# Giving the first batch's query projection its own SBUF tile, used by the ScalarE relu and by the TensorE numerator product

A Trainium2 kernel in raw Bass, reviewed for correctness before it was run.

## The reference

~~~python
import numpy as np
import jax
import jax.numpy as jnp
def _softmax(x, axis=-1):
    return jax.nn.softmax(x, axis=axis)
def _gelu(x):
    return jax.nn.gelu(x, approximate=True)
def _silu(x):
    return jax.nn.silu(x)
def _sigmoid(x):
    return jax.nn.sigmoid(x)
def _layernorm(x, axis=-1, eps=1e-05):
    m = jnp.mean(x, axis=axis, keepdims=True)
    v = jnp.var(x, axis=axis, keepdims=True)
    return (x - m) / jnp.sqrt(v + eps)
def _scatter_add(tgt, idx, src, axis=0):
    return tgt.at[idx].add(src)
def _segment_sum(src, seg, n):
    return jax.ops.segment_sum(src, seg, n)
kernel_name = 'mk_seq_postln_d1_jaxref_r4_d13f98'
def setup_inputs(seed: int=0):
    np.random.seed(seed)
    _w = jnp.asarray
    def _L0_attn_setup():
        import jax, jax.numpy as jnp
        import numpy as np
        NUM_HEADS = 32
        EPS = 1e-15
        key = jax.random.key(seed)
        k1, k2, k3, k4 = jax.random.split(key, 4)
        B, N, C = (8, 1024, 256)
        x = jax.random.normal(k1, (B, N, C), dtype=jnp.float32)
        qkv_weight = jax.random.normal(k2, (3 * C, C), dtype=jnp.float32) * C ** (-0.5)
        proj_weight = jax.random.normal(k3, (C, C), dtype=jnp.float32) * C ** (-0.5)
        proj_bias = jax.random.normal(k4, (C,), dtype=jnp.float32) * 0.01
        return {'x': x, 'qkv_weight': qkv_weight, 'proj_weight': proj_weight, 'proj_bias': proj_bias}
    _L0_attn_in = _L0_attn_setup()
    def _L0_ffn_setup():
        import jax, jax.numpy as jnp
        import numpy as np
        DIM = 256
        HIDDEN = 768
        SCALE = 1.0 / 127.0
        def _dequant(w_int, dtype):
            return w_int.astype(dtype) * jnp.asarray(SCALE, dtype)
        key = jax.random.key(seed)
        k_x, k_g, k_u, k_d = jax.random.split(key, 4)
        x = jax.random.normal(k_x, (4, 512, DIM), dtype=jnp.float32)
        w_gate = jax.random.randint(k_g, (HIDDEN, DIM), -127, 128, dtype=jnp.int32)
        w_up = jax.random.randint(k_u, (HIDDEN, DIM), -127, 128, dtype=jnp.int32)
        w_down = jax.random.randint(k_d, (DIM, HIDDEN), -127, 128, dtype=jnp.int32)
        return {'x': x, 'w_gate': w_gate, 'w_up': w_up, 'w_down': w_down}
    _L0_ffn_in = _L0_ffn_setup()
    _d = {'L0_attn_x': _L0_attn_in['x'], 'L0_attn_qkv_weight': _L0_attn_in['qkv_weight'], 'L0_attn_proj_weight': _L0_attn_in['proj_weight'], 'L0_attn_proj_bias': _L0_attn_in['proj_bias'], 'L0_ffn_w_gate': _L0_ffn_in['w_gate'], 'L0_ffn_w_up': _L0_ffn_in['w_up'], 'L0_ffn_w_down': _L0_ffn_in['w_down']}
    _x0 = _d['L0_attn_x']
    _d['L0_attn_x'] = jax.random.normal(jax.random.fold_in(jax.random.key(seed), 1), (16, 512, 256), dtype=_x0.dtype)
    del _x0
    return _d
def reference(L0_attn_x, L0_attn_qkv_weight, L0_attn_proj_weight, L0_attn_proj_bias, L0_ffn_w_gate, L0_ffn_w_up, L0_ffn_w_down):
    def _L0_attn_ref(x, qkv_weight, proj_weight, proj_bias):
        import jax, jax.numpy as jnp
        import numpy as np
        NUM_HEADS = 32
        EPS = 1e-15
        B, N, C = x.shape
        H = NUM_HEADS
        D = C // H
        qkv = jax.nn.relu(jnp.einsum('bnc,oc->bno', x, qkv_weight))
        qkv = qkv.reshape(B, N, 3, H, D)
        q, k, v = (qkv[:, :, 0], qkv[:, :, 1], qkv[:, :, 2])
        v_pad = jnp.concatenate([v, jnp.ones((B, N, H, 1), dtype=v.dtype)], axis=-1)
        vk = jnp.einsum('bnhe,bnhd->bhed', v_pad.astype(jnp.float32), k.astype(jnp.float32))
        vk_q = jnp.einsum('bhed,bnhd->bnhe', vk, q.astype(jnp.float32))
        proj_input = (vk_q[..., :D] / (vk_q[..., D:] + EPS)).astype(qkv.dtype)
        proj_input = proj_input.reshape(B, N, C)
        y = jnp.einsum('bnc,oc->bno', proj_input, proj_weight) + proj_bias
        return y
    def _L0_ffn_ref(x, w_gate, w_up, w_down):
        import jax, jax.numpy as jnp
        import numpy as np
        DIM = 256
        HIDDEN = 768
        SCALE = 1.0 / 127.0
        def _dequant(w_int, dtype):
            return w_int.astype(dtype) * jnp.asarray(SCALE, dtype)
        wg = _dequant(w_gate, x.dtype)
        wu = _dequant(w_up, x.dtype)
        wd = _dequant(w_down, x.dtype)
        gate = jnp.einsum('bsd,hd->bsh', x, wg)
        up = jnp.einsum('bsd,hd->bsh', x, wu)
        h = jax.nn.silu(gate) * up
        return jnp.einsum('bsh,dh->bsd', h, wd)
    x = L0_attn_x
    x = _layernorm(x + _L0_attn_ref(x, L0_attn_qkv_weight, L0_attn_proj_weight, L0_attn_proj_bias), axis=-1)
    x = _layernorm(x + _L0_ffn_ref(x, L0_ffn_w_gate, L0_ffn_w_up, L0_ffn_w_down), axis=-1)
    return x
_drawn_inputs = setup_inputs
def setup_inputs(seed=0):
    import zlib
    import numpy as np
    out = dict(_drawn_inputs(seed))
    spreads = {}
    factors = {'L0_attn_proj_bias': 4.639}
    for name, (base, spread) in spreads.items():
        noise = np.random.default_rng([zlib.crc32(name.encode()), seed]).standard_normal(out[name].shape)
        drawn = base * np.exp(spread * noise) if base else spread * noise
        out[name] = jnp.asarray(drawn.astype(out[name].dtype))
    for name, factor in factors.items():
        out[name] = (out[name] * factor).astype(out[name].dtype)
    return out
~~~

## The kernel before

This version failed with a data race:

~~~text
RaceCondition: Single-core race (core 0)
WRITE(qT) without proper synchronization with prior op READ(qT) which is PE instruction #57, but this WRITE is only synchronized with PE instructions through #50.
Prior Instruction I-725 :  PE Matmult wait:S[q_ok1]>=1 out=[dt.float32@abcd_ps_set:[[2048, 128], [1, 144]]] in=[dt.float32@vk_set:[[288, 128], [1, 144]], dt.float32@qT_set:[[1024, 128], [1, 128]]] start_tensor_calc=True stop_tensor_calc=True tile_size=(128, 128) tile_position=(0, 0) 
Current Instruction I-197 : ACT Activation wait:S[q_mm0]>=2 out=[dt.float32@qT_set:[[1024, 128], [1, 512]]] in=[dt.float32@gate_ps0_set:[[512, 128], [1, 512]], 0, 1, 0] func=ActivationFunctionType.Relu  update:S[q_ok0]++1
~~~

~~~python
from contextlib import ExitStack
import numpy as np
import concourse.bass as bass
from concourse import mybir
FP32 = mybir.dt.float32
FP32R = mybir.dt.float32r
INT32 = mybir.dt.int32
ALU = mybir.AluOpType
ACT = mybir.ActivationFunctionType
AX = mybir.AxisListType
P = 128
NB, TB = 16, 512
C = 256
HEADS, HD = 32, 8
HID = 768
KC = C // P
HH = HEADS // KC
NT = TB // P
NH = HID // P
BANK = 512
VW = P + 2
NW = P + HH
DEN_EPS = 1e-15
LN_EPS = 1e-5
WSCALE = float(np.float32(1.0 / 127.0))
class Stage:
    def __init__(self, sem, step=1):
        self.sem, self.step = sem, step
    def done(self, instruction):
        return instruction.then_inc(self.sem, self.step)
    def wait(self, engine, b):
        if not isinstance(b, int) or b >= 0:
            engine.wait_ge(self.sem, (b + 1) * self.step)
def build(nc, x, xT, q_w, kv_w, proj_w, bias, gate_w, up_w, down_w, shape_consts, out):
    ctx = ExitStack()
    with ctx:
        def sb(name, shape, dt=FP32):
            return ctx.enter_context(nc.sbuf_tensor(name, shape, dt))
        def stage(name, step=1):
            return Stage(ctx.enter_context(nc.semaphore(name)), step)
        def stages(name, n):
            return [stage(f"{name}{k}") for k in range(n)]
        consts = sb("consts", [P, 2 * P + HH])
        ident = consts[:, 0:P]
        hblock = consts[:, P:2 * P]
        hcol = consts[:, 2 * P:]
        bias_sb = sb("bias_sb", [P, C])
        ones_col = sb("ones_col", [P, 1])
        wq_raw, wkv_raw = sb("wq_raw", [P, KC, C]), sb("wkv_raw", [P, KC, 2 * C])
        wp_raw = sb("wp_raw", [P, KC, C])
        wg_raw = sb("wg_raw", [P, KC, HID], INT32)
        wu_raw = sb("wu_raw", [P, KC, HID], INT32)
        wd_raw = sb("wd_raw", [P, NH, C], INT32)
        wq_hi, wq_lo = sb("wq_hi", [P, KC, C], FP32R), sb("wq_lo", [P, KC, C], FP32R)
        wkv_hi, wkv_lo = sb("wkv_hi", [P, KC, 2 * C], FP32R), sb("wkv_lo", [P, KC, 2 * C], FP32R)
        wp_hi, wp_lo = sb("wp_hi", [P, KC, C], FP32R), sb("wp_lo", [P, KC, C], FP32R)
        wg_hi, wg_lo = sb("wg_hi", [P, KC, HID], FP32R), sb("wg_lo", [P, KC, HID], FP32R)
        wu_hi, wu_lo = sb("wu_hi", [P, KC, HID], FP32R), sb("wu_lo", [P, KC, HID], FP32R)
        wd_hi, wd_lo = sb("wd_hi", [P, NH, C], FP32R), sb("wd_lo", [P, NH, C], FP32R)
        lo_squares = sb("lo_squares", [P, 3])
        lo_junk = sb("lo_junk", [P, KC * HID])
        lo_flag = sb("lo_flag", [1, 1])
        xT_raw = sb("xT_raw", [P, KC, TB])
        xT_hi, xT_lo = sb("xT_hi", [P, KC, TB], FP32R), sb("xT_lo", [P, KC, TB], FP32R)
        x_raw = sb("x_raw", [P, NT * C])
        xb = sb("xb", [P, NT * C])
        qT = sb("qT", [P, KC, TB])
        kv = sb("kv", [P, NT, 2 * KC, VW])
        vk = sb("vk", [P, KC, NW])
        den = sb("den", [P, NT, HEADS])
        rden = sb("rden", [P, NT, HEADS])
        att = sb("att", [P, NT, C])
        attT_hi, attT_lo = sb("attT_hi", [P, KC, TB], FP32R), sb("attT_lo", [P, KC, TB], FP32R)
        r1 = sb("r1", [P, NT, C])
        st1, mv1 = sb("st1", [P, NT, 6]), sb("mv1", [P, NT, 2])
        ve1, rstd1 = sb("ve1", [P, NT]), sb("rstd1", [P, NT])
        x1, x1_last = sb("x1", [P, NT, C]), sb("x1_last", [P, NT, C])
        x1T_hi, x1T_lo = sb("x1T_hi", [P, KC, TB], FP32R), sb("x1T_lo", [P, KC, TB], FP32R)
        silu = sb("silu", [P, 2, TB])
        h = sb("h", [P, NH, TB])
        h_hi, h_lo = sb("h_hi", [P, NH, TB], FP32R), sb("h_lo", [P, NH, TB], FP32R)
        r2 = sb("r2", [P, NT, C])
        st2, mv2 = sb("st2", [P, NT, 6]), sb("mv2", [P, NT, 2])
        ve2, rstd2 = sb("ve2", [P, NT]), sb("rstd2", [P, NT])
        out_sb, out_last = sb("out_sb", [P, NT, C]), sb("out_last", [P, NT, C])
        minus_half, ln_eps = sb("minus_half", [P, NT]), sb("ln_eps", [P, NT])
        gate_ps = [ctx.enter_context(nc.psum_tensor(f"gate_ps{n}", [P, BANK], FP32)) for n in range(2)]
        up_ps = [ctx.enter_context(nc.psum_tensor(f"up_ps{n}", [P, BANK], FP32)) for n in range(2)]
        abcd = ctx.enter_context(nc.psum_tensor("abcd_ps", [P, 4, BANK], FP32))
        A, B, CC, D = (abcd[:, n, :] for n in range(4))
        num_ps = abcd[:, :, 0:KC * NW].rearrange("p t (k n) -> p t k n", k=KC)
        wq_in, wkv_in, wp_in, wg_in, wu_in, wd_in = (stage(f"{n}_in", 16) for n in ("wq", "wkv", "wp", "wg", "wu", "wd"))
        consts_in, bias_in = stage("consts_in", 16), stage("bias_in", 16)
        wq_hi_ok, wq_lo_ok, wkv_hi_ok, wkv_lo_ok = (stage(f"{n}_ok") for n in ("wq_hi", "wq_lo", "wkv_hi", "wkv_lo"))
        w_hi_ok, wp_lo_ok, ffn_lo_ok = stage("w_hi_ok"), stage("wp_lo_ok"), stages("ffn_lo_ok", 3)
        squares_ok, flag_mm, flag_ok = stages("squares_ok", 3), stage("flag_mm"), stage("flag_ok")
        ones_ok, pool_consts_ok = stage("ones_ok"), stage("pool_consts_ok")
        xT_in, x_in, stored = stage("xT_in", 16), stage("x_in", 16), stage("stored", 16)
        xT_hi_ok, xT_lo_ok, xb_ok = stage("xT_hi_ok"), stage("xT_lo_ok"), stage("xb_ok")
        q_mm, q_ok = stages("q_mm", KC), stages("q_ok", KC)
        kv_mm, kv_ok = stages("kv_mm", NT), stages("kv_ok", NT)
        vk_mm, ksum_ok, vk_ok = stage("vk_mm"), stage("ksum_ok"), stage("vk_ok")
        num_mm, den_ok, rden_ok, att_ok = stage("num_mm"), stage("den_ok"), stage("rden_ok"), stage("att_ok")
        attT_mm, attT_hi_ok, attT_lo_ok = stages("attT_mm", KC), stages("attT_hi_ok", KC), stages("attT_lo_ok", KC)
        proj_mm, r1_ok = stages("proj_mm", 2), stages("r1_ok", 2)
        st1_ok, mv1_ok, ve1_ok, rstd1_ok, x1_ok = (stage(f"{n}_ok") for n in ("st1", "mv1", "ve1", "rstd1", "x1"))
        x1T_mm, x1T_hi_ok, x1T_lo_ok = stages("x1T_mm", KC), stages("x1T_hi_ok", KC), stages("x1T_lo_ok", KC)
        gate_mm, up_mm = stages("gate_mm", NH), stages("up_mm", NH)
        silu_ok, h_ok = stages("silu_ok", NH), stages("h_ok", NH)
        h_hi_ok, h_lo_ok = stages("h_hi_ok", NH), stages("h_lo_ok", NH)
        down_mm, r2_ok = stages("down_mm", 2), stages("r2_ok", 2)
        st2_ok, mv2_ok, ve2_ok, rstd2_ok, out_ok = (stage(f"{n}_ok") for n in ("st2", "mv2", "ve2", "rstd2", "out"))
        st2_pair, mv2_pair, ve2_pair = stages("st2_pair", 2), stages("mv2_pair", 2), stages("ve2_pair", 2)
        rstd2_pair, out_pair = stages("rstd2_pair", 2), stages("out_pair", 2)
        def f32(tile):
            return tile.bitcast(FP32)
        block = ctx.enter_context(nc.Block())
        @block.sync
        def _(sp):
            def load_xT(b):
                xT_lo_ok.wait(sp, b - 1)
                xT_in.done(sp.dma_start(xT_raw[:], xT[b]))
            def step(n):
                any_n = not isinstance(n, int)
                if any_n or n + 1 < NB:
                    load_xT(n + 1)
                if any_n or n >= 2:
                    out_ok.wait(sp, n - 2)
                    stored.done(sp.dma_start(out[n - 2], out_sb[:].rearrange("p t c -> p (t c)")))
                    stored.wait(sp, n - 2)
                if any_n or n < NB:
                    xb_ok.wait(sp, n - 1)
                    x_in.done(sp.dma_start(x_raw[:], x[n]))
            load_xT(0)
            wq_in.done(sp.dma_start(wq_raw[:], q_w))
            wkv_in.done(sp.dma_start(wkv_raw[:], kv_w))
            consts_in.done(sp.dma_start(consts[:], shape_consts))
            x_in.done(sp.dma_start(x_raw[:], x[0]))
            bias_in.done(sp.dma_start(bias_sb[:], bias.partition_broadcast(P)))
            wp_in.done(sp.dma_start(wp_raw[:], proj_w))
            load_xT(1)
            wg_in.done(sp.dma_start(wg_raw[:], gate_w))
            wu_in.done(sp.dma_start(wu_raw[:], up_w))
            wd_in.done(sp.dma_start(wd_raw[:], down_w))
            step(1)
            with sp.Fori(2, NB - 1) as n:
                step(n)
            step(NB - 1)
            step(NB)
            for n in range(2):
                out_pair[n].wait(sp, 0)
                halves = slice(n * 2 * C, (n + 1) * 2 * C)
                stored.done(sp.dma_start(out[NB - 1][:, halves],
                                         out_last[:, 2 * n:2 * n + 2, :].rearrange("p t c -> p (t c)")))
            sp.wait_ge(stored.sem, 16 * (NB + 1))
        @block.gpsimd
        def _(pool):
            nc.gpsimd.memset(ln_eps[:], LN_EPS)
            pool_consts_ok.done(nc.gpsimd.memset(minus_half[:], -0.5))
            def rstd(b, mv, mv_ok, ve, ve_ok, rs, rs_ok, tiles=slice(0, NT)):
                mv_ok.wait(pool, b)
                ve_ok.done(nc.gpsimd.tensor_tensor(ve[:, tiles], mv[:, tiles, 1], ln_eps[:, tiles], ALU.add))
                ve_ok.wait(pool, b)
                rs_ok.done(nc.gpsimd.tensor_tensor(rs[:, tiles], ve[:, tiles], minus_half[:, tiles], ALU.pow))
            def rstd_1(b):
                rstd(b, mv1, mv1_ok, ve1, ve1_ok, rstd1, rstd1_ok)
            def rstd_2(b):
                rstd(b, mv2, mv2_ok, ve2, ve2_ok, rstd2, rstd2_ok)
            def xT_lo_of(b):
                xT_hi_ok.wait(pool, b)
                xT_lo_ok.done(nc.gpsimd.tensor_tensor(xT_lo[:], xT_raw[:], f32(xT_hi[:]), ALU.subtract))
            def xb_of(b):
                x_in.wait(pool, b)
                r1_ok[1].wait(pool, b - 1)
                xb_ok.done(nc.gpsimd.tensor_tensor(
                    xb[:].rearrange("p (t c) -> p t c", t=NT), x_raw[:].rearrange("p (t c) -> p t c", t=NT),
                    bias_sb[:].unsqueeze(1).to_broadcast([P, NT, C]), ALU.add))
            wq_hi_ok.wait(pool, 0)
            wq_lo_ok.done(nc.gpsimd.tensor_tensor(wq_lo[:], wq_raw[:], f32(wq_hi[:]), ALU.subtract))
            pool_consts_ok.wait(pool, 0)
            bias_in.wait(pool, 0)
            xb_of(0)
            rstd_1(0)
            with pool.Fori(1, NB - 1) as i:
                xT_lo_of(i + 1)
                xb_of(i)
                rstd_1(i)
                rstd_2(i - 1)
            xb_of(NB - 1)
            rstd_1(NB - 1)
            rstd_2(NB - 2)
            for n in range(2):
                rstd(0, mv2, mv2_pair[n], ve2, ve2_pair[n], rstd2, rstd2_pair[n], slice(2 * n, 2 * n + 2))
        @block.scalar
        def _(act):
            def relu(dst, src, ok):
                ok.done(nc.scalar.activation(dst, src, ACT.Relu))
            def rounded(dst, src, ok):
                ok.done(nc.scalar.activation(dst, src, ACT.Copy))
            def silu_of(b, *blocks):
                for j in blocks:
                    gate_mm[j].wait(act, b)
                    silu_ok[j].done(nc.scalar.activation(silu[:, j % 2, :], gate_ps[j % 2][:], ACT.Silu, scale=WSCALE))
            def h_hi_of(b, *blocks):
                for j in blocks:
                    h_ok[j].wait(act, b)
                    rounded(h_hi[:, j, :], h[:, j, :], h_hi_ok[j])
            def xT_hi_of(b):
                xT_in.wait(act, b)
                kv_mm[NT - 1].wait(act, b - 1)
                rounded(xT_hi[:], xT_raw[:], xT_hi_ok)
            def q_relu(b, banks=(CC, D)):
                for k in range(KC):
                    q_mm[k].wait(act, b)
                    relu(qT[:, k, :], banks[k], q_ok[k])
            def kv_relu(t, b, bank):
                kv_mm[t].wait(act, b)
                relu(kv[:, t, :, 0:P], bank.rearrange("p (n c) -> p n c", c=P), kv_ok[t])
            def T_hi_of(b, T_mm, T_hi, T_hi_ok, banks):
                for k in range(KC):
                    T_mm[k].wait(act, b)
                    rounded(T_hi[:, k, :], banks[k], T_hi_ok[k])
            def attT_hi_of(b):
                T_hi_of(b, attT_mm, attT_hi, attT_hi_ok, (A, B))
            def x1T_hi_of(b):
                T_hi_of(b, x1T_mm, x1T_hi, x1T_hi_ok, (CC, D))
            nc.scalar.preload_act_table(ACT.Silu)
            wq_in.wait(act, 0)
            rounded(wq_hi[:], wq_raw[:], wq_hi_ok)
            wkv_in.wait(act, 0)
            rounded(wkv_hi[:], wkv_raw[:], wkv_hi_ok)
            q_relu(0)
            for t in range(NT):
                kv_relu(t, 0, (A, B)[t % 2])
            xT_hi_of(1)
            q_relu(1, (gate_ps[0][:], gate_ps[1][:]))
            kv_relu(0, 1, up_ps[0][:])
            kv_relu(1, 1, up_ps[1][:])
            attT_hi_of(0)
            kv_relu(2, 1, gate_ps[0][:])
            kv_relu(3, 1, gate_ps[1][:])
            for n, lo in enumerate((wg_lo, wu_lo, wd_lo)):
                ffn_lo_ok[n].wait(act, 0)
                if n:
                    squares_ok[n - 1].wait(act, 0)
                squares_ok[n].done(nc.scalar.activation(
                    lo_junk[:], f32(lo[:]).rearrange("p a b -> p (a b)"), ACT.Square, accum_out=lo_squares[:, n:n + 1]))
            x1T_hi_of(0)
            def step(i, qkv=True):
                silu_of(i - 1, 0)
                if qkv:
                    xT_hi_of(i + 1)
                h_hi_of(i - 1, 0)
                silu_of(i - 1, 1)
                h_hi_of(i - 1, 1)
                silu_of(i - 1, 2, 3)
                h_hi_of(i - 1, 2, 3)
                attT_hi_of(i)
                silu_of(i - 1, 4, 5)
                h_hi_of(i - 1, 4, 5)
                if qkv:
                    q_relu(i + 1)
                    kv_relu(0, i + 1, A)
                    kv_relu(1, i + 1, B)
                x1T_hi_of(i)
                if qkv:
                    kv_relu(2, i + 1, A)
                    kv_relu(3, i + 1, B)
            with act.Fori(1, NB - 1) as i:
                step(i)
            step(NB - 1, qkv=False)
            silu_of(NB - 1, 0)
            for j in range(NH):
                if j + 1 < NH:
                    silu_of(NB - 1, j + 1)
                h_hi_of(NB - 1, j)
        @block.vector
        def _(dve):
            def rounded(hi, raw, ok, n=0):
                ok.done(nc.vector.tensor_copy(hi, raw))
                ok.wait(dve, n)
            def minus_hi(lo, raw, hi):
                return nc.vector.tensor_tensor(lo, raw, f32(hi), ALU.subtract)
            def h_of(b, *blocks):
                for j in blocks:
                    silu_ok[j].wait(dve, b)
                    up_mm[j].wait(dve, b)
                    h_ok[j].done(nc.vector.scalar_tensor_tensor(
                        out=h[:, j, :], in0=up_ps[j % 2][:], scalar=WSCALE, in1=silu[:, j % 2, :],
                        op0=ALU.mult, op1=ALU.mult))
            def h_lo_of(b, *blocks):
                for j in blocks:
                    h_hi_ok[j].wait(dve, b)
                    h_lo_ok[j].done(minus_hi(h_lo[:, j, :], h[:, j, :], h_hi[:, j, :]))
            def xT_lo_of(b):
                xT_hi_ok.wait(dve, b)
                xT_lo_ok.done(minus_hi(xT_lo[:], xT_raw[:], xT_hi[:]))
            def vk_of(b):
                vk_mm.wait(dve, b)
                vkv = A[:, 0:KC * VW].rearrange("p (k n) -> p k n", k=KC)
                nc.vector.tensor_tensor(vk[:, :, 0:P], vkv[:, :, 0:P],
                                        hblock.unsqueeze(1).to_broadcast([P, KC, P]), ALU.mult)
                vk_ok.done(nc.vector.tensor_tensor(vk[:, :, P:NW], vkv[:, :, P:P + 1].to_broadcast([P, KC, HH]),
                                                   hcol.unsqueeze(1).to_broadcast([P, KC, HH]), ALU.mult))
            def att_of(b):
                num_mm.wait(dve, b)
                den_ok.done(nc.vector.tensor_scalar(
                    den[:].rearrange("p t (k n) -> p t k n", k=KC), num_ps[:, :, :, P:NW], DEN_EPS, None, ALU.add))
                den_ok.wait(dve, b)
                rden_ok.done(nc.vector.reciprocal(rden[:], den[:]))
                rden_ok.wait(dve, b)
                for t in range(NT):
                    last = nc.vector.tensor_tensor(
                        att[:, t, :].rearrange("p (k n e) -> p k n e", k=KC, e=HD),
                        num_ps[:, t, :, 0:P].rearrange("p k (n e) -> p k n e", e=HD),
                        rden[:, t, :].rearrange("p (k n) -> p k n", k=KC).unsqueeze(3).to_broadcast([P, KC, HH, HD]),
                        ALU.mult)
                att_ok.done(last)
            def T_lo_of(b, T_hi_ok, T_lo_ok, T_hi, T_lo, banks):
                for k in range(KC):
                    T_hi_ok[k].wait(dve, b)
                    T_lo_ok[k].done(minus_hi(T_lo[:, k, :], banks[k], T_hi[:, k, :]))
            def attT_lo_of(b):
                T_lo_of(b, attT_hi_ok, attT_lo_ok, attT_hi, attT_lo, (A, B))
            def x1T_lo_of(b):
                T_lo_of(b, x1T_hi_ok, x1T_lo_ok, x1T_hi, x1T_lo, (CC, D))
            def pair(tile, n):
                return tile[:, 2 * n:2 * n + 2, :].rearrange("p t c -> p (t c)")
            def stats(st, r, n, ok=None):
                for t in (2 * n, 2 * n + 1):
                    last = nc.vector.bn_stats(st[:, t, :], r[:, t, :])
                if ok:
                    ok.done(last)
            def aggregated(st, mv, ok, tiles=range(NT)):
                for t in tiles:
                    last = nc.vector.bn_aggr(mv[:, t, :], st[:, t, :])
                ok.done(last)
            def r1_of(b):
                xb_ok.wait(dve, b)
                for n in range(2):
                    proj_mm[n].wait(dve, b)
                    r1_ok[n].done(nc.vector.tensor_tensor(pair(r1, n), (CC, D)[n],
                                                          xb[:, n * 2 * C:(n + 1) * 2 * C], ALU.add))
                    r1_ok[n].wait(dve, b)
                    stats(st1, r1, n, st1_ok if n else None)
            def r2_add(b, n, x1_of_b):
                down_mm[n].wait(dve, b)
                r2_ok[n].done(nc.vector.scalar_tensor_tensor(
                    out=pair(r2, n), in0=(A, B)[n], scalar=WSCALE, in1=pair(x1_of_b, n), op0=ALU.mult, op1=ALU.add))
            def normed(dst, r, mv, rs, ok, tiles=range(NT)):
                for t in tiles:
                    last = nc.vector.tensor_scalar(dst[:, t, :], r[:, t, :], mv[:, t, 0:1], rs[:, t:t + 1],
                                                   ALU.subtract, ALU.mult)
                ok.done(last)
            def x1_of(b, dst):
                rstd1_ok.wait(dve, b)
                normed(dst, r1, mv1, rstd1, x1_ok)
            def out_of(b):
                rstd2_ok.wait(dve, b)
                normed(out_sb, r2, mv2, rstd2, out_ok)
            xT_in.wait(dve, 0)
            xT_hi_ok.done(nc.vector.tensor_copy(xT_hi[:], xT_raw[:]))
            xT_lo_of(0)
            wkv_hi_ok.wait(dve, 0)
            wkv_lo_ok.done(minus_hi(wkv_lo[:], wkv_raw[:], wkv_hi[:]))
            nc.vector.memset(kv[:, :, :, P:VW], 1.0)
            ones_ok.done(nc.vector.memset(ones_col[:], 1.0))
            wp_in.wait(dve, 0)
            rounded(wp_hi[:], wp_raw[:], w_hi_ok, 0)
            wp_lo_ok.done(minus_hi(wp_lo[:], wp_raw[:], wp_hi[:]))
            wg_in.wait(dve, 0)
            rounded(wg_hi[:], wg_raw[:], w_hi_ok, 1)
            ffn_lo_ok[0].done(minus_hi(wg_lo[:], wg_raw[:], wg_hi[:]))
            xT_lo_of(1)
            consts_in.wait(dve, 0)
            vk_of(0)
            wu_in.wait(dve, 0)
            rounded(wu_hi[:], wu_raw[:], w_hi_ok, 2)
            ffn_lo_ok[1].done(minus_hi(wu_lo[:], wu_raw[:], wu_hi[:]))
            att_of(0)
            attT_lo_of(0)
            wd_in.wait(dve, 0)
            rounded(wd_hi[:], wd_raw[:], w_hi_ok, 3)
            ffn_lo_ok[2].done(minus_hi(wd_lo[:], wd_raw[:], wd_hi[:]))
            r1_of(0)
            st1_ok.wait(dve, 0)
            aggregated(st1, mv1, mv1_ok)
            x1_of(0, x1)
            flag_mm.wait(dve, 0)
            flag_ok.done(nc.vector.reduce_sum(lo_flag[:], up_ps[0][0:1, 0:3], AX.X))
            x1T_lo_of(0)
            with dve.Fori(1, NB - 1) as i:
                h_of(i - 1, 0)
                h_lo_of(i - 1, 0)
                vk_of(i)
                h_of(i - 1, 1)
                h_lo_of(i - 1, 1)
                att_of(i)
                h_of(i - 1, 2, 3)
                h_lo_of(i - 1, 2, 3)
                attT_lo_of(i)
                h_of(i - 1, 4, 5)
                h_lo_of(i - 1, 4, 5)
                r1_of(i)
                st1_ok.wait(dve, i)
                r2_add(i - 1, 0, x1)
                aggregated(st1, mv1, mv1_ok)
                r2_ok[0].wait(dve, i - 1)
                stats(st2, r2, 0)
                r2_add(i - 1, 1, x1)
                r2_ok[1].wait(dve, i - 1)
                stats(st2, r2, 1, st2_ok)
                st2_ok.wait(dve, i - 1)
                x1_of(i, x1)
                aggregated(st2, mv2, mv2_ok)
                out_of(i - 1)
                x1T_lo_of(i)
            i = NB - 1
            h_of(i - 1, 0)
            h_lo_of(i - 1, 0)
            vk_of(i)
            h_of(i - 1, 1)
            h_lo_of(i - 1, 1)
            att_of(i)
            h_of(i - 1, 2, 3)
            h_lo_of(i - 1, 2, 3)
            attT_lo_of(i)
            h_of(i - 1, 4, 5)
            h_lo_of(i - 1, 4, 5)
            r1_of(i)
            st1_ok.wait(dve, i)
            aggregated(st1, mv1, mv1_ok)
            x1_of(i, x1_last)
            r2_add(i - 1, 0, x1)
            x1T_lo_of(i)
            r2_ok[0].wait(dve, i - 1)
            stats(st2, r2, 0)
            r2_add(i - 1, 1, x1)
            r2_ok[1].wait(dve, i - 1)
            stats(st2, r2, 1, st2_ok)
            st2_ok.wait(dve, i - 1)
            aggregated(st2, mv2, mv2_ok)
            stored.wait(dve, i - 2)
            out_of(i - 1)
            i = NB
            h_of(i - 1, 0)
            for j in range(NH):
                if j + 1 < NH:
                    h_of(i - 1, j + 1)
                h_lo_of(i - 1, j)
            for n in range(2):
                tiles = range(2 * n, 2 * n + 2)
                r2_add(i - 1, n, x1_last)
                r2_ok[n].wait(dve, i - 1)
                stats(st2, r2, n, st2_pair[n])
                st2_pair[n].wait(dve, 0)
                aggregated(st2, mv2, mv2_pair[n], tiles)
            for n in range(2):
                rstd2_pair[n].wait(dve, 0)
                normed(out_last, r2, mv2, rstd2, out_pair[n], range(2 * n, 2 * n + 2))
        @block.tensor
        def _(pe):
            mm = nc.tensor.matmul
            flag = pe.alloc_register("ffn_weights_need_lo")
            def add_up(dst, pairs, start=True, stop=True):
                for n, (lhsT, rhs) in enumerate(pairs):
                    last = mm(dst, lhsT, rhs, start=start and n == 0, stop=stop and n == len(pairs) - 1)
                return last
            def q_of(b, banks=(CC, D), free=None):
                for k in range(KC):
                    o = slice(k * P, (k + 1) * P)
                    if free:
                        free[k].wait(pe, b - 1)
                    add_up(banks[k], [(wq_hi[:, c, o], xt[:, c, :]) for c in range(KC) for xt in (xT_hi, xT_lo)],
                           stop=False)
                    if isinstance(b, int) and b == 0 and k == 0:
                        wq_lo_ok.wait(pe, 0)
                    q_mm[k].done(add_up(banks[k], [(wq_lo[:, c, o], xT_hi[:, c, :]) for c in range(KC)], start=False))
            def kv_of(t, b, bank):
                tok = slice(t * P, (t + 1) * P)
                kv_mm[t].done(add_up(bank, [p for c in range(KC) for p in (
                    (xT_lo[:, c, tok], wkv_hi[:, c, :]),
                    (xT_hi[:, c, tok], wkv_hi[:, c, :]),
                    (xT_hi[:, c, tok], wkv_lo[:, c, :]))]))
            def vk_of(b):
                kv_ok[NT - 1].wait(pe, b)
                for k in range(KC):
                    vk_mm_last = add_up(A[:, k * VW:(k + 1) * VW],
                                        [(kv[:, t, k, 0:P], kv[:, t, KC + k, :]) for t in range(NT)])
                vk_mm.done(vk_mm_last)
            def num_of(b):
                vk_ok.wait(pe, b)
                q_ok[KC - 1].wait(pe, b)
                for t in range(NT):
                    for k in range(KC):
                        last = mm(abcd[:, t, k * NW:(k + 1) * NW], qT[:, k, t * P:(t + 1) * P], vk[:, k, :],
                                  start=True, stop=True)
                num_mm.done(last)
            def transposed(src, banks, mms):
                for k in range(KC):
                    for t in range(NT):
                        last = nc.tensor.transpose(banks[k][:, t * P:(t + 1) * P], src[:, t, k * P:(k + 1) * P], ident)
                    mms[k].done(last)
            def attT_of(b):
                att_ok.wait(pe, b)
                transposed(att, (A, B), attT_mm)
            def x1T_of(b, src):
                x1_ok.wait(pe, b)
                transposed(src, (CC, D), x1T_mm)
            def proj_of(b):
                attT_lo_ok[KC - 1].wait(pe, b)
                for t in range(NT):
                    tok = slice(t * P, (t + 1) * P)
                    last = add_up((CC, D)[t // 2][:, (t % 2) * C:(t % 2 + 1) * C], [p for c in range(KC) for p in (
                        (attT_lo[:, c, tok], wp_hi[:, c, :]),
                        (attT_hi[:, c, tok], wp_hi[:, c, :]),
                        (attT_hi[:, c, tok], wp_lo[:, c, :]))])
                    if t % 2:
                        proj_mm[t // 2].done(last)
            def gate_up(b, *blocks):
                for j in blocks:
                    if j == 0:
                        x1T_lo_ok[KC - 1].wait(pe, b)
                    if j >= 2:
                        h_ok[j - 2].wait(pe, b)
                    o = slice(j * P, (j + 1) * P)
                    gate_hi, up_hi, gate_lo, up_lo = (
                        [(w[:, c, o], x1T[:, c, :]) for c in range(KC) for x1T in (x1T_hi, x1T_lo)]
                        for w in (wg_hi, wu_hi, wg_lo, wu_lo))
                    gate, up = gate_ps[j % 2][:], up_ps[j % 2][:]
                    add_up(gate, gate_hi[:-1], stop=False)
                    add_up(up, up_hi[:-1], stop=False)
                    with pe.If_ne(flag, 0):
                        add_up(gate, gate_lo, start=False, stop=False)
                        add_up(up, up_lo, start=False, stop=False)
                    gate_mm[j].done(add_up(gate, gate_hi[-1:], start=False))
                    up_mm[j].done(add_up(up, up_hi[-1:], start=False))
            def down_of(b, tiles=range(NT)):
                for t in tiles:
                    tok = slice(t * P, (t + 1) * P)
                    dst = (A, B)[t // 2][:, (t % 2) * C:(t % 2 + 1) * C]
                    for j in range(NH):
                        if t == 0:
                            h_lo_ok[j].wait(pe, b)
                        if j == NH - 1:
                            with pe.If_ne(flag, 0):
                                add_up(dst, [(part[:, jj, tok], wd_lo[:, jj, :]) for jj in range(NH)
                                             for part in (h_hi, h_lo)], start=False, stop=False)
                        last = add_up(dst, [(h_hi[:, j, tok], wd_hi[:, j, :]), (h_lo[:, j, tok], wd_hi[:, j, :])],
                                      start=j == 0, stop=j == NH - 1)
                    if t % 2:
                        down_mm[t // 2].done(last)
            def last_part(i):
                down_of(i - 1)
                xT_lo_ok.wait(pe, i + 1)
                q_of(i + 1, free=r1_ok)
                for t in range(2):
                    r2_ok[t].wait(pe, i - 1)
                    kv_of(t, i + 1, (A, B)[t])
                q_ok[KC - 1].wait(pe, i + 1)
                x1T_of(i, x1)
                for t in range(2, NT):
                    kv_ok[t - 2].wait(pe, i + 1)
                    kv_of(t, i + 1, (A, B)[t % 2])
            def middle_part(i):
                gate_up(i - 1, 1)
                num_of(i)
                gate_up(i - 1, 2, 3)
                attT_of(i)
                gate_up(i - 1, 4, 5)
                proj_of(i)
            wq_hi_ok.wait(pe, 0)
            xT_lo_ok.wait(pe, 0)
            q_of(0)
            wkv_lo_ok.wait(pe, 0)
            for t in range(NT):
                kv_ok[t % 2].wait(pe, 0 if t >= 2 else -1)
                kv_of(t, 0, (A, B)[t % 2])
            ones_ok.wait(pe, 0)
            vk_of(0)
            xT_lo_ok.wait(pe, 1)
            q_of(1, (gate_ps[0][:], gate_ps[1][:]))
            num_of(0)
            kv_of(0, 1, up_ps[0][:])
            kv_of(1, 1, up_ps[1][:])
            consts_in.wait(pe, 0)
            attT_of(0)
            q_ok[0].wait(pe, 1)
            kv_of(2, 1, gate_ps[0][:])
            wp_lo_ok.wait(pe, 0)
            proj_of(0)
            q_ok[1].wait(pe, 1)
            kv_of(3, 1, gate_ps[1][:])
            vk_of(1)
            squares_ok[2].wait(pe, 0)
            flag_mm.done(mm(up_ps[0][0:1, 0:3], ones_col[:], lo_squares[:], start=True, stop=True))
            x1T_of(0, x1)
            flag_ok.wait(pe, 0)
            pe.reg_load(flag, lo_flag[:].bitcast(INT32))
            gate_up(0, 0)
            middle_part(1)
            last_part(1)
            with pe.Fori(2, NB - 1) as i:
                gate_up(i - 1, 0)
                vk_of(i)
                middle_part(i)
                last_part(i)
            i = NB - 1
            gate_up(i - 1, 0)
            vk_of(i)
            middle_part(i)
            down_of(i - 1, range(0, NT - 1))
            x1T_of(i, x1_last)
            down_of(i - 1, range(NT - 1, NT))
            gate_up(i, *range(NH))
            r2_ok[1].wait(pe, i - 1)
            down_of(i)
def kernel(L0_attn_x, L0_attn_qkv_weight, L0_attn_proj_weight, L0_attn_proj_bias,
           L0_ffn_w_gate, L0_ffn_w_up, L0_ffn_w_down):
    import concourse.bacc as bacc
    from concourse.bass_utils import run_bass_kernel_spmd
    def blocks(w):
        w = np.asarray(w)
        return np.ascontiguousarray(w.T.reshape(w.shape[1] // P, P, w.shape[0]).transpose(1, 0, 2))
    x = np.ascontiguousarray(np.asarray(L0_attn_x))
    head = np.arange(P) // HD
    arrays = {
        "x_tok": x.reshape(NB, P, NT * C),
        "x_chan": np.ascontiguousarray(x.reshape(NB, P, NT, KC, P).transpose(0, 4, 3, 2, 1)).reshape(NB, P, KC, TB),
        "w_q": blocks(np.asarray(L0_attn_qkv_weight)[:C]),
        "w_kv": blocks(np.asarray(L0_attn_qkv_weight)[C:]),
        "w_proj": blocks(L0_attn_proj_weight),
        "b_proj": np.asarray(L0_attn_proj_bias),
        "w_gate": blocks(L0_ffn_w_gate),
        "w_up": blocks(L0_ffn_w_up),
        "w_down": blocks(L0_ffn_w_down),
        "shape_consts": np.concatenate([np.eye(P), head[:, None] == head[None, :], head[:, None] == np.arange(HH)],
                                       axis=1).astype(np.float32),
    }
    nc = bacc.Bacc("TRN2", target_bir_lowering=False, num_devices=1)
    args = [nc.dram_tensor(n, a.shape, mybir.dt.from_np(a.dtype), kind="ExternalInput").ap() for n, a in arrays.items()]
    out = nc.dram_tensor("out", (NB, P, NT * C), FP32, kind="ExternalOutput").ap()
    build(nc, *args, out)
    result = run_bass_kernel_spmd(nc, [arrays], core_ids=[0])
    return result.results[0]["out"].reshape(x.shape)
~~~

## The change

The prologue computes the queries of batch 1 early, before TensorE has used those of batch 0, so the two batches must not share one query tile. The change adds `qT_first`, lets `q_relu` take a destination and `num_of` take a source, and routes batch 0 through the new tile. Batches 1 to 15 keep `qT`, where program order on TensorE already separates a read from the next write. The early overlap stays, with no added wait.

~~~diff
--- before.py
+++ after.py
@@ -63,9 +63,9 @@
         xT_raw = sb("xT_raw", [P, KC, TB])
         xT_hi, xT_lo = sb("xT_hi", [P, KC, TB], FP32R), sb("xT_lo", [P, KC, TB], FP32R)
         x_raw = sb("x_raw", [P, NT * C])
         xb = sb("xb", [P, NT * C])
-        qT = sb("qT", [P, KC, TB])
+        qT, qT_first = sb("qT", [P, KC, TB]), sb("qT_first", [P, KC, TB])
         kv = sb("kv", [P, NT, 2 * KC, VW])
         vk = sb("vk", [P, KC, NW])
         den = sb("den", [P, NT, HEADS])
         rden = sb("rden", [P, NT, HEADS])
@@ -208,12 +208,12 @@
             def xT_hi_of(b):
                 xT_in.wait(act, b)
                 kv_mm[NT - 1].wait(act, b - 1)
                 rounded(xT_hi[:], xT_raw[:], xT_hi_ok)
-            def q_relu(b, banks=(CC, D)):
+            def q_relu(b, banks=(CC, D), dst=qT):
                 for k in range(KC):
                     q_mm[k].wait(act, b)
-                    relu(qT[:, k, :], banks[k], q_ok[k])
+                    relu(dst[:, k, :], banks[k], q_ok[k])
             def kv_relu(t, b, bank):
                 kv_mm[t].wait(act, b)
                 relu(kv[:, t, :, 0:P], bank.rearrange("p (n c) -> p n c", c=P), kv_ok[t])
             def T_hi_of(b, T_mm, T_hi, T_hi_ok, banks):
@@ -228,9 +228,9 @@
             wq_in.wait(act, 0)
             rounded(wq_hi[:], wq_raw[:], wq_hi_ok)
             wkv_in.wait(act, 0)
             rounded(wkv_hi[:], wkv_raw[:], wkv_hi_ok)
-            q_relu(0)
+            q_relu(0, dst=qT_first)
             for t in range(NT):
                 kv_relu(t, 0, (A, B)[t % 2])
             xT_hi_of(1)
             q_relu(1, (gate_ps[0][:], gate_ps[1][:]))
@@ -487,14 +487,14 @@
                 for k in range(KC):
                     vk_mm_last = add_up(A[:, k * VW:(k + 1) * VW],
                                         [(kv[:, t, k, 0:P], kv[:, t, KC + k, :]) for t in range(NT)])
                 vk_mm.done(vk_mm_last)
-            def num_of(b):
+            def num_of(b, q=qT):
                 vk_ok.wait(pe, b)
                 q_ok[KC - 1].wait(pe, b)
                 for t in range(NT):
                     for k in range(KC):
-                        last = mm(abcd[:, t, k * NW:(k + 1) * NW], qT[:, k, t * P:(t + 1) * P], vk[:, k, :],
+                        last = mm(abcd[:, t, k * NW:(k + 1) * NW], q[:, k, t * P:(t + 1) * P], vk[:, k, :],
                                   start=True, stop=True)
                 num_mm.done(last)
             def transposed(src, banks, mms):
                 for k in range(KC):
@@ -579,9 +579,9 @@
             ones_ok.wait(pe, 0)
             vk_of(0)
             xT_lo_ok.wait(pe, 1)
             q_of(1, (gate_ps[0][:], gate_ps[1][:]))
-            num_of(0)
+            num_of(0, qT_first)
             kv_of(0, 1, up_ps[0][:])
             kv_of(1, 1, up_ps[1][:])
             consts_in.wait(pe, 0)
             attT_of(0)
~~~

## The check

The check is the build for the chip, then a run in the instruction-level simulator with its race detector on. The run must end, and the outputs must be finite and agree with the reference within bounds. The ways it can end:

A. it passes
B. a data race: two accesses to the same memory (SBUF, PSUM or DRAM) that nothing orders, a PSUM bank conflict among them
C. a semaphore race: a wait that different increments can meet, or an increment or clear that is not ordered with a wait and can change what the wait sees
D. deadlock or hang: instructions wait on each other for ever, whether the build finds the cycle, the simulator stops, or the run times out
E. NaN or inf turns up in an output or on the way
F. wrong values: finite, but they differ from the reference by more than the check allows
G. a read of memory that was never written or still holds another tile's data, or an access out of bounds
H. the build refuses the kernel: no space, an operand or instruction that the hardware rules do not allow, or a check of the builder such as low-precision accumulation
I. the chip stops the program with an error

## The review, before the run

**Reported race.** `q_relu(0, dst=qT_first)` is the only writer of `qT_first`, and `num_of(0, qT_first)` the only reader. `q_ok[KC - 1].wait(pe, b)` orders them. `q_relu(1, ...)` is now the first write of `qT`. `num_of(1)` reads it after `q_ok[1]` reaches 2. `q_relu(2)` waits for `q_mm` of batch 2, which TensorE issues in `last_part(1)`, after `num_of(1)`. Later trips repeat that order, so the reported race is closed.

**Other prologue reuse, found safe.**
- `kv`: `kv_relu(0, 1, ...)` waits for a matmul issued after `vk_of(0)`.
- `xT_hi`: the write for batch 1 waits for `kv_mm[NT - 1]`.
- `vk`: the DVE write for batch 1 waits for `vk_mm`, issued after `num_of(0)`.
- Banks A to D for `num_of(0)`: A is covered by `vk_ok`, B by `kv_ok[3]`, CC and D by `q_ok[1]`.
- `gate_ps` before `kv_of(2, 1)` and `kv_of(3, 1)`: `q_ok[0]` and `q_ok[1]` at batch 1.
- `up_ps[0]` for the flag: `kv_ok[3]` at batch 1 follows the earlier relu on ScalarE.

**Steady loop, found safe.**
- CC and D are freed by `free=r1_ok`, A and B by `r2_ok`, and gate/up banks by `h_ok[j - 2]`.
- `out_sb`: `x[n]` is loaded only after `stored.wait(sp, n - 2)`. DVE reaches `out_of(n - 1)` only after `xb_ok` of n, so the store has finished.
- `h_hi` and `h_lo` are rewritten only after `up_mm` of the next batch, which follows `down_of` on TensorE.
- `mv2_ok` gets 14 increments in the loop and one after it. GpSimd waits for batches 0 to 14.
- No cycle was found among SP, GpSimd, ACT, DVE and PE.

**Shapes and numerics.** `qT_first` has the shape and dtype of `qT`. Both relus write all of it, so nothing unwritten is read. The arithmetic is unchanged.

**SBUF space.** Every `sb(...)` enters one `ExitStack`, so all tensors stay live together. Bytes per partition:
- `consts`, `bias_sb`, `ones_col`: 1,088 + 1,024 + 4 = 2,116.
- Raw weights: 8,192 for q, kv and proj, plus 3 × 6,144 = 18,432 for the FFN. Running total 28,740.
- hi/lo weights: 4,096 + 8,192 + 4,096 + 36,864 = 53,248. Total 81,988.
- `lo_squares`, `lo_junk`, `lo_flag`: 6,160. Total 88,148.
- `xT_raw`, `xT_hi`, `xT_lo`, `x_raw`, `xb`: 5 × 4,096 = 20,480. Total 108,628.
- `qT` and `qT_first`: 8,192. Total 116,820.
- `kv` 8,320, `vk` 1,152, `den` and `rden` 1,024: total 127,316.
- `att`, `attT_hi`, `attT_lo`, `r1`: 16,384, and 160 of statistics. Total 143,860.
- `x1`, `x1_last`, `x1T_hi`, `x1T_lo`, `silu`: 20,480. Total 164,340.
- `h`, `h_hi`, `h_lo`: 36,864. Total 201,204.
- `r2` 4,096, statistics 160, `out_sb` and `out_last` 8,192, the two small constants 32: total 213,684.

The Trainium skill's page "SBUF — State Buffer" gives 224 KiB per partition on trn2, less 16 KiB for DMA descriptor scratch. That leaves about 208 KiB, or 212,992 bytes. The old version needed 209,588 and fitted with 3,404 to spare. The new tile needs 4,096, so the sum is 692 bytes over before any alignment padding. No tensor is released early and none aliases another. The kernel issues no DMA from GpSimd, but nothing in `bacc.Bacc("TRN2", ...)` asks for the scratch to be given back.

The line that deserves least trust is `qT, qT_first = sb("qT", [P, KC, TB]), sb("qT_first", [P, KC, TB])`. The ordering repair is right, but the allocation should fail before any instruction runs. The remaining doubt is whether the full 16 KiB is withheld in this build.

Chances: A 0.13, B 0.04, C 0.01, D 0.01, E 0.005, F 0.01, G 0.005, H 0.785, I 0.005.

Forecast: H

## The result

The version was refused by the build.

~~~text
AssertionError: ran out of SBUF while allocating tensor out_last (dt.float32[128, 4, 256]); need 4096B, have 3136B (base=226208, top=229344)
  line 643, in kernel: build(nc, *args, out)
  line 85, in build: out_sb, out_last = sb("out_sb", [P, NT, C]), sb("out_last", [P, NT, C])
  line 38, in sb: return ctx.enter_context(nc.sbuf_tensor(name, shape, dt))
~~~

## The repair

A later version passed the same check. Against the failing version:

~~~diff
--- before.py
+++ after.py
@@ -58,7 +58,6 @@
         wu_hi, wu_lo = sb("wu_hi", [P, KC, HID], FP32R), sb("wu_lo", [P, KC, HID], FP32R)
         wd_hi, wd_lo = sb("wd_hi", [P, NH, C], FP32R), sb("wd_lo", [P, NH, C], FP32R)
         lo_squares = sb("lo_squares", [P, 3])
-        lo_junk = sb("lo_junk", [P, KC * HID])
         lo_flag = sb("lo_flag", [1, 1])
         xT_raw = sb("xT_raw", [P, KC, TB])
         xT_hi, xT_lo = sb("xT_hi", [P, KC, TB], FP32R), sb("xT_lo", [P, KC, TB], FP32R)
@@ -78,6 +77,7 @@
         x1T_hi, x1T_lo = sb("x1T_hi", [P, KC, TB], FP32R), sb("x1T_lo", [P, KC, TB], FP32R)
         silu = sb("silu", [P, 2, TB])
         h = sb("h", [P, NH, TB])
+        lo_junk = h[:].rearrange("p j t -> p (j t)")[:, 0:KC * HID]
         h_hi, h_lo = sb("h_hi", [P, NH, TB], FP32R), sb("h_lo", [P, NH, TB], FP32R)
         r2 = sb("r2", [P, NT, C])
         st2, mv2 = sb("st2", [P, NT, 6]), sb("mv2", [P, NT, 2])
@@ -244,7 +244,7 @@
                 if n:
                     squares_ok[n - 1].wait(act, 0)
                 squares_ok[n].done(nc.scalar.activation(
-                    lo_junk[:], f32(lo[:]).rearrange("p a b -> p (a b)"), ACT.Square, accum_out=lo_squares[:, n:n + 1]))
+                    lo_junk, f32(lo[:]).rearrange("p a b -> p (a b)"), ACT.Square, accum_out=lo_squares[:, n:n + 1]))
             x1T_hi_of(0)
             def step(i, qkv=True):
                 silu_of(i - 1, 0)
~~~

## Which parts matter

Each of these was run through the same check:

- only the part of the repair at lines 81 to 81 (from `h_hi, h_lo = sb("h_hi", [P, NH, TB], FP32R), sb("h_lo", [P, NH, TB], F`) of the failing version: was refused by the build, as before
- only the part of the repair at lines 247 to 247 (from `lo_junk[:], f32(lo[:]).rearrange("p a b -> p (a b)"), ACT.Square, accu`) of the failing version: was refused by the build, as before
- the repair without its part at lines 61 to 61 (from `lo_junk = sb("lo_junk", [P, KC * HID])`) of the failing version: was refused by the build, as before
- the repair without its part at lines 247 to 247 (from `lo_junk[:], f32(lo[:]).rearrange("p a b -> p (a b)"), ACT.Square, accu`) of the failing version: passed the check

## Why

**The fault.** The change adds one SBUF tile to a kernel that was nearly full: `qT, qT_first = sb("qT", [P, KC, TB]), sb("qT_first", [P, KC, TB])`. `qT_first` takes 2 × 512 × 4 = 4,096 bytes per partition. Every `sb(...)` enters the one `ExitStack`, so no tile is given back while `build` runs.

**The arithmetic.** Adding the declared sizes in code order, from `consts` through `out_sb`, gives 209,556 bytes per partition. The message puts the next free byte at `base=226208`, which is 16,652 higher. That difference is 16,384 + 268.

The 16,384 matches the 16 KiB DMA descriptor scratch that the Trainium skill's page "SBUF — State Buffer" subtracts from 224 KiB. The 268 is padding or other reserve. Rounding small tiles such as `ones_col` and `ve1` up to 32 bytes would explain 140 of it; the other 128 is not explained. `top=229344` is 224 KiB less 32 bytes.

From 226,208 to 229,344 there are 3,136 bytes, and `out_last` needs 4 × 256 × 4 = 4,096. It is 960 short. `minus_half` and `ln_eps` come after it and would need room as well.

The tool names `out_last` only because it is the tile in hand when space ends. Without `qT_first` the base there would be 222,112 and `out_last` would fit. The version before was indeed built and reached the race detector.

**The repair.** Deleting `lo_junk = sb("lo_junk", [P, KC * HID])` frees 2 × 768 × 4 = 6,144 bytes, more than the whole shortage. The run without that deletion was refused as before, so this repair does not work without the deletion.

The new line `lo_junk = h[:].rearrange("p j t -> p (j t)")[:, 0:KC * HID]` gives the name a home in the first 1,536 of the 3,072 floats per partition of `h`. Alone it was refused, because the old allocation still stood. Deleting the old tile without this line was not run; by the code, the Square activations would then have no `lo_junk`.

The edit from `lo_junk[:]` to `lo_junk` has no bearing on the fault. Alone it was refused, and the repair without it passed.

**Cure or silence.** This is a cure: space is really freed, and the borrowed space is idle. Nothing reads `lo_junk`; only `accum_out` matters. The Square activations on ScalarE come before `silu_of(0, 0)`. TensorE waits on `squares_ok[2]` before it issues `gate_up(0, 0)`. DVE first writes `h` in `h_of(0, 0)`, after `silu_ok[0]`, so the last Square is ordered before that write.

The repaired version keeps `qT_first` and passes with the race detector on. The routing of batch 0 through a separate tile is therefore sound; only its space was missing.

**Not settled.** The message does not say what fills the 268 bytes or the 32 bytes at the top.

## On a chip

The build stops before a program exists, so nothing reaches a chip. The declared tiles alone, 213,684 bytes, are less than the active memory, but with the reserve counted the limit is not only the checker's: placed at 226,208, `out_last` would end at 230,304, which is 928 bytes past the 229,376 bytes of active memory per partition given by the Trainium skill's page "SBUF — State Buffer", in what that page calls an unbacked address hole. What an access there would do is not shown.

## The review in hindsight

The review was right, and the deciding step was to add up every `sb(...)` tile after noting that they all stay live in one `ExitStack`. Its sum of 213,684 bytes against 212,992 was "692 bytes over before any alignment padding".

That agrees with the tool. The 692, plus the 268 bytes seen below `out_last`, plus 32 at the top, plus 32 if the two last small tiles are rounded to 32 bytes, gives 1,024. The tool's 960 plus two such 32-byte tiles is also 1,024.

Its remaining doubt was whether the full 16 KiB would be withheld; the base in the message fits that it was.

One figure was loose. The "3,404 to spare" for the old version left out padding and the reserve at the top. The message implies about 3,072 when small tiles are rounded to 32 bytes. That does not change the conclusion, since either is less than 4,096.

Its closing of the reported race through `qT_first` is borne out by the repaired version, which keeps that tile and passes.

## What to carry to other kernels

When a race is repaired by giving a value a second buffer, add up the SBUF bytes per partition of every tile that is live at once, and compare with about 208 KiB on trn2 rather than 224 KiB, leaving some room for padding. The tile named in an out-of-space message is the one in hand when space ended, not always the one that caused it. Look first for a scratch output that nothing reads: it may be able to share a tile that is idle then. Check that the scratch writes are ordered after every earlier access to that tile and before its next real write.
